# A change to a kernel

A Trainium2 kernel in Tile. Each change is traced through the code before it is run; then its result is given, and at the end why.

## The inputs

From the reference program:

~~~python
kernel_name = 'mk_xattn_ffn_d2_seqx_r8_8b9961'
~~~

The reference program's inputs, by name, type and shape:

~~~text
x: float32 [32, 64, 512]
ctx_4096: float32 [32, 64, 512]
mask_1x1xSxS2_ff0: float32 [1, 1, 64, 64]
L0_xattn_Wq_w: float32 [512, 512]
L0_xattn_Wq_b: float32 [512]
L0_xattn_Wk_w: float32 [512, 512]
L0_xattn_Wk_b: float32 [512]
L0_xattn_fn_w: float32 [512]
L0_xattn_qn_w: float32 [512]
L0_xattn_kn_w: float32 [512]
L0_ffn_c1_w: float32 [16, 512]
L0_ffn_c2_w: float32 [1792, 16]
L0_ffn_w1: float32 [1792, 512]
L0_ffn_w2t: float32 [1792, 512]
L1_xattn_Wq: float32 [4096, 512]
L1_xattn_Wk: float32 [1024, 512]
L1_xattn_Wv: float32 [1024, 512]
L1_xattn_Wo: float32 [512, 4096]
L1_xattn_q_norm_w: float32 [128]
L1_xattn_k_norm_w: float32 [128]
L1_ffn_weight: float32 [512, 512]
L1_ffn_bias: float32 [512]
L1_ffn_centroids: float32 [64, 512]
L1_ffn_assignments: int32 [512]
~~~

## The kernel

This version passes the check below. Parts that the changes do not touch are left out, as marked.

~~~python
from contextlib import ExitStack, contextmanager
import concourse.bass as bass
import concourse.tile as tile
from concourse import mybir
from concourse.masks import make_identity
from concourse._compat import with_exitstack
F32 = mybir.dt.float32
I32 = mybir.dt.int32
AF = mybir.ActivationFunctionType
ALU = mybir.AluOpType
AX = mybir.AxisListType
PSUM = bass.MemoryType.PSUM
P = 128
B = 32
S = 64
D = 512
C = D // P
NT = B * S // P
INTER = 1792
QW = 448
BLK = 32
NBQ = QW // BLK
HC = INTER // 2 // P
RANK = 16
G = 8
J = 4
HD = 128
NCL = 64
# ... lines 29 to 54 left out
):
    nc = tc.nc
    const = ctx.enter_context(tc.tile_pool(name="const", bufs=1))
    small = ctx.enter_context(tc.tile_pool(name="small", bufs=4))
    xpool = ctx.enter_context(tc.tile_pool(name="xpool", bufs=1))
    ident = const.tile([P, P], F32, name="ident")
    make_identity(nc, ident)
    ones = const.tile([P, 1], F32, name="ones")
    nc.vector.memset(ones, 1.0)
    eps5 = const.tile([P, 1], F32, name="eps5")
    nc.vector.memset(eps5, 1e-5)
    eps6 = const.tile([P, 1], F32, name="eps6")
    nc.vector.memset(eps6, 1e-6)
    down = const.tile([P, BLK], F32, name="down")
    nc.gpsimd.iota(
        down, pattern=[[-1, BLK]], base=BLK, channel_multiplier=0,
        allow_small_or_imprecise_dtypes=True,
    )
    XG = [xpool.tile([P, 4, D], F32, name=f"x_{i}", tag=f"x_{i}") for i in range(4)]
    X = [XG[t // 4][:, t % 4, :] for t in range(NT)]
    dram = ctx.enter_context(tc.tile_pool(name="dram", bufs=1, space=bass.MemoryType.DRAM))
    def ln_stats(mv, t):
        st = small.tile([P, 6], F32, name="st", tag="st")
        nc.vector.bn_stats(st, X[t])
        nc.vector.bn_aggr(mv, st)
    def ln_apply(xn, t, mean, rstd):
        nc.vector.tensor_scalar(xn, X[t], mean, rstd, ALU.subtract, ALU.mult)
    def layernorm(xn, t):
        mv = small.tile([P, 2], F32, name="mv", tag="mv")
        ln_stats(mv, t)
        rs = small.tile([P, 1], F32, name="rs", tag="rs")
        nc.scalar.activation(rs, mv[:, 1:2], AF.Sqrt, bias=eps5)
        nc.vector.reciprocal(rs, rs)
        ln_apply(xn, t, mv[:, 0:1], rs)
    def four_sums(eng, s, w11, w12, w21, w22, right, steps=(0, 1, 2, 3)):
        if right:
            pairs = ((w12, w11), (w22, s[0]), (w22, w12), (w21, s[1]))
        else:
            pairs = ((w21, w22), (s[0], w11), (w11, w21), (w12, s[1]))
        for k in steps:
            op = ALU.add if k == 0 and not right else ALU.subtract
            ins = eng.tensor_tensor(s[k], *pairs[k], op)
        return ins.ins
    ORDER = (1, 5, 6, 2, 7, 3, 4)
    UNUSED = {False: 2, True: 1}
    LEFT = {1: 0, 2: 1, 3: 7, 4: 3, 5: 4, 6: 5, 7: 6}
    RIGHT = {1: 0, 2: 2, 3: 3, 4: 7, 5: 4, 6: 5, 7: 6}
    def winograd(bank, mm, keep, put):
        b1 = bank()
        mm(1, b1, True)
        e1 = keep(0, b1)
        b2 = bank()
        mm(5, b2, True)
        e5 = keep(1, b2)
        mm(6, b1, False)
        u2 = keep(2, b1)
        b3 = bank()
        mm(2, b3, True)
        put(0, 0, b3, e1)
        mm(7, b1, False)
        put(1, 1, b1, e5)
        mm(3, b2, False)
        put(0, 1, b2, u2)
        mm(4, b1, False)
        put(1, 0, b1, None)
    def q_quarter(g, k):
        return wq1[g][:, 2 * (k % 2) : 2 * (k % 2) + 2, 256 * (k // 2) : 256 * (k // 2) + 256]
    def kv_quarter(p, k):
        return wkv1[2 * p + k % 2][:, 2 * (k // 2) : 2 * (k // 2) + 2, :]
    def o_quarter(g, k):
        return wo1[g][:, 2 * (k // 2) : 2 * (k // 2) + 2, 256 * (k % 2) : 256 * (k % 2) + 256]
    def kept(name, n):
        return [
            [dram.tile([P, 2, 256], F32, name=f"{name}_{g}_{k}", tag=f"{name}_{g}_{k}") for k in range(4)]
            for g in range(n)
        ]
    WQS, WKS, WOS = kept("wqs", G), kept("wks", G // 2), kept("wos", G)
    def transposed(ps, src):
        for c in range(C):
            nc.tensor.transpose(ps[:, c, :], src[:, c * P : (c + 1) * P], ident)
    with ExitStack() as l0:
        w1pool = l0.enter_context(tc.tile_pool(name="ffnw1", bufs=1, side="right"))
        C1R = w1pool.tile([P, C, 4, 32], F32, name="C1R")
        C2R = w1pool.tile([P, QW], F32, name="C2R")
        nc.vector.memset(C1R, 0.0)
        def place(n):
            return w1pool.tile([P, 2, QW], F32, name=n, tag=n)
        W1 = [[place(f"w1_{u}_{k}") for k in range(4)] for u in range(2)]
        for u in range(2):
            s = [place(f"w1s_{u}_{k}") for k in range(3)]
            W1[u] += [s[0], s[1], W1[u][UNUSED[True]], s[2]]
        prepool = l0.enter_context(tc.tile_pool(name="ffnprep", bufs=2, reuse_waits="tile"))
        W2S = [dram.tile([P, HC, 256], F32, name=f"w2s_{k}", tag=f"w2s_{k}") for k in range(4)]
        def prep(p, ps_t):
            xT = prepool.tile([P, C, 2 * P], F32, name=f"xT2_{p}", tag="xT2")
            for m in range(2):
                xn = prepool.tile([P, D], F32, name="xn2", tag="xn2")
                layernorm(xn, 2 * p + m)
                pt = ps_t.tile([P, C, P], F32, name="pt2", tag="pt")
                transposed(pt, xn)
                nc.scalar.copy(xT[:, :, m * P : (m + 1) * P], pt)
            pz = ps_t.tile([P, 2 * P], F32, name="pz", tag="pt")
            for c in range(C):
                nc.tensor.matmul(
                    pz, C1R[:, c].rearrange("p q r -> p (q r)"), xT[:, c, :],
                    start=c == 0, stop=c == C - 1,
                )
            z = prepool.tile([P, 2 * P], F32, name="z", tag="z", bufs=1)
            nc.scalar.copy(z, pz)
            return xT, z
        def sums(xT):
            q = [xT[:, 2 * k : 2 * k + 2, m * P : (m + 1) * P] for m in range(2) for k in range(2)]
            s = [prepool.tile([P, 2, P], F32, name=f"xs{k}", tag=f"xs{k}") for k in range(3)]
            q += [s[0], s[1], q[UNUSED[False]], s[2]]
            four_sums(nc.gpsimd, q[4:], *q[:4], False)
            return q
        with ExitStack() as pa:
            wpool = pa.enter_context(tc.tile_pool(name="l0w", bufs=1))
            wk = pa.enter_context(tc.tile_pool(name="l0work", bufs=2))
            ps_t = pa.enter_context(tc.tile_pool(name="ps_t", bufs=3, space=PSUM))
            ps_m = pa.enter_context(tc.tile_pool(name="ps_m", bufs=3, space=PSUM))
            ps_s = pa.enter_context(tc.tile_pool(name="ps_s", bufs=2, space=PSUM))
            WQ = wpool.tile([P, C, D], F32, name="WQ")
            WK = wpool.tile([P, C, D], F32, name="WK")
            bq = wpool.tile([P, D], F32, name="bq")
            bk = wpool.tile([P, D], F32, name="bk")
            fnb = wpool.tile([P, D], F32, name="fnb")
            colt = const.tile([P, 14], F32, name="colt")
            wqk = wpool.tile([P, C], F32, name="wqk")
            bmask = wpool.tile([P, P], F32, name="bmask")
# ... lines 185 to 187 left out
            def rows_of(i, ap):
                return ap[2 * i * P : (2 * i + 2) * P, :].rearrange("(a p) d -> p a d", p=P)
            def load_tokens(i):
                nc.sync.dma_start(XG[i // 2][:, 2 * (i % 2) : 2 * (i % 2) + 2, :], rows_of(i, x))
            def load_context(i):
                cn = wk.tile([P, 2, D], F32, name=f"cn_{i}", tag="cn", bufs=4)
                nc.sync.dma_start(cn, rows_of(i, cnat))
                return cn
            def load_turned(i):
                ct = wk.tile([P, C, 2 * P], F32, name=f"ct_{i}", tag="ct", bufs=2)
                nc.sync.dma_start(ct, cT[i // 2][:, :, 2 * P * (i % 2) : 2 * P * (i % 2 + 1)])
                return ct
            def norm_tokens(i, rs):
                mv = small.tile([P, 2, 2], F32, name="mv2", tag="mv2")
                for tt in range(2):
                    ln_stats(mv[:, tt, :], 2 * i + tt)
                nc.scalar.activation(rs, mv[:, :, 1], AF.Sqrt, bias=eps5)
                nc.vector.reciprocal(rs, rs)
                xn = wk.tile([P, 2, D], F32, name="xn", tag="xn")
                for tt in range(2):
                    ln_apply(xn[:, tt, :], 2 * i + tt, mv[:, tt, 0:1], rs[:, tt : tt + 1])
                return xn
            def norm_context(cn, rs):
                ss = small.tile([P, 2], F32, name="ss", tag="ss")
                for tt in range(2):
                    scr = wk.tile([P, D], F32, name="scr", tag="scr", bufs=1)
                    nc.scalar.activation(scr, cn[:, tt, :], AF.Square, accum_out=ss[:, tt : tt + 1])
                nc.scalar.activation(rs, ss, AF.Sqrt, bias=eps6, scale=1.0 / D)
                nc.vector.reciprocal(rs, rs)
            def norm(i, cn):
                rs = small.tile([P, 4], F32, name="rs4", tag="rs4")
                xn = norm_tokens(i, rs[:, 0:2])
                if i > 0:
                    norm_context(cn, rs[:, 2:4])
                return xn, rs
            def project(i, ct, xn, rs):
                kb = wk.tile([P, 2, D], F32, name=f"kb_{i}", tag="kb")
                qT = wk.tile([P, 2, C, P], F32, name=f"qT_{i}", tag="qT")
                sq = small.tile([P, 4], F32, name="sq4", tag="sq4")
                xT = wk.tile([P, 2, C, P], F32, name="xT", tag="xT")
                qb = wk.tile([P, 2, D], F32, name="qb", tag="qb", bufs=1)
                for tt in range(2):
                    pt = ps_t.tile([P, C, P], F32, name="pt", tag="pt")
# ... lines 231 to 235 left out
                for tt in range(2):
                    pk = ps_m.tile([P, D], F32, name="pk", tag="pm")
# ... lines 238 to 244 left out
                    scr = wk.tile([P, D], F32, name="scr", tag="scr", bufs=1)
                    nc.scalar.activation(scr, kb[:, tt, :], AF.Square, accum_out=sq[:, 2 + tt : 3 + tt])
                for tt in range(2):
                    pq = ps_m.tile([P, D], F32, name="pq", tag="pm")
# ... lines 249 to 251 left out
                    scr = wk.tile([P, D], F32, name="scr", tag="scr", bufs=1)
                    nc.scalar.activation(scr, qb[:, tt, :], AF.Square, accum_out=sq[:, tt : tt + 1])
                for tt in range(2):
                    pt = ps_t.tile([P, C, P], F32, name="ptq", tag="pt")
# ... lines 256 to 260 left out
            def attend0(i, cn, rs, kb, qT, sq):
                psc = ps_s.tile([P, 2, P], F32, name="psc", tag="psc")
                s1 = wk.tile([P, 2, P], F32, name="s1", tag="s1")
                for tt in range(2):
# ... lines 265 to 267 left out
                    pt = ps_t.tile([P, C, P], F32, name="ptk", tag="pt")
                    transposed(pt, kb[:, tt, :])
                    kT = wk.tile([P, C, P], F32, name="kT", tag="kT")
# ... lines 271 to 281 left out
                nm = small.tile([P, 2], F32, name="nm", tag="nm")
                nc.vector.tensor_reduce(nm, s1, AX.X, ALU.max, negate=True)
                sm = small.tile([P, 2], F32, name="sm", tag="sm")
# ... lines 285 to 290 left out
                pa_t = ps_t.tile([P, 2, P], F32, name="pa_t", tag="pt")
                for tt in range(2):
                    nc.tensor.transpose(pa_t[:, tt, :], s1[:, tt, :], ident)
                aT = wk.tile([P, 2, P], F32, name="aT", tag="aT")
                nc.scalar.copy(aT, pa_t)
                return (sm, aT), normed.ins
            def add_values(i, cn, sm, aT):
                for tt in range(2):
                    po = ps_m.tile([P, D], F32, name="po", tag="pm")
                    nc.tensor.matmul(po, aT[:, tt, :], cn[:, tt, :], start=True, stop=True)
                    xt = X[2 * i + tt]
                    nc.vector.scalar_tensor_tensor(xt, po, sm[:, tt : tt + 1], xt, ALU.mult, ALU.add)
            ct = {0: wk.tile([P, C, 2 * P], F32, name="ct_0", tag="ct", bufs=2)}
# ... lines 304 to 322 left out
            def started_behind(ins):
                n = len(nc.cur_bb.bb.instructions)
                yield
                for it in nc.cur_bb.bb.instructions[n:]:
                    if it.engine == mybir.EngineType.Pool:
                        tc.add_manual_dep(
                            it, ins.name,
                            mybir.DependencyInfo(mybir.DependencyClass.Sync, mybir.DependencyReason.DATA),
                        )
            def piece_of_w2(c):
                w = wpool.tile([P, 4, 256], F32, name=f"w2p_{c}", tag="w2p")
                s = wpool.tile([P, 3, 256], F32, name=f"w2t_{c}", tag="w2t")
                nc.sync.dma_start(w.rearrange("p (a b) d -> p a (b d)", a=2), w2[:, c : c + HC + 1 : HC, :])
                w = [w[:, k, :] for k in range(4)]
                s = [s[:, 0, :], s[:, 1, :], w[UNUSED[True]], s[:, 2, :]]
                def store():
                    for k in range(4):
                        nc.sync.dma_start(W2S[k][:, c, :], s[k])
                return lambda: four_sums(nc.gpsimd, s, *w, True), store
            NP = NT // 2
# ... lines 343 to 345 left out
            for i in range(NP + 2):
# ... lines 347 to 360 left out
                if 1 <= i < 5:
                    u, kk = (i - 1) // 2, (i - 1) % 2
                    for n in range(2):
                        nc.sync.dma_start(
                            W1[u][2 * kk + n],
                            w1[:, 2 * kk : 2 * kk + 2, (2 * u + n) * QW : (2 * u + n + 1) * QW],
# ... lines 367 to 380 left out
                if 1 <= i <= HC:
                    with started_behind(normed):
                        sum_up()
                        for n in range(*{3: (0, 2), 4: (2, 4), 5: (4, 6), 6: (6, 7), 7: (7, 8)}.get(i, (0, 0))):
                            w = W1[n // 4]
                            four_sums(nc.gpsimd, w[4:], *w[:4], True, (n % 4,))
            xT, z = prep(0, ps_t)
            xq = sums(xT)
        with ExitStack() as pb:
            wk = pb.enter_context(tc.tile_pool(name="ffnwork", bufs=2, reuse_waits="tile"))
            gpool = pb.enter_context(tc.tile_pool(name="ffng", bufs=1, reuse_waits="tile"))
            w2pool = pb.enter_context(
                tc.tile_pool(name="ffnw2", bufs=1, side="right", reuse_waits="tile")
            )
            ps_p = pb.enter_context(tc.tile_pool(name="ps_p", bufs=4, space=PSUM, reuse_waits="tile"))
            ps_t = pb.enter_context(tc.tile_pool(name="ps_t1", bufs=2, space=PSUM, reuse_waits="tile"))
            ps_i = pb.enter_context(tc.tile_pool(name="ps_i", bufs=1, space=PSUM, reuse_waits="tile"))
            W2 = [
                None if k == UNUSED[True] else w2pool.tile([P, HC, 256], F32, name=f"w2_{k}", tag=f"w2_{k}")
# ... lines 400 to 409 left out
            down_b = down[:, None, :].to_broadcast([P, 2 * NBQ, BLK])
            def chosen(z, u, m):
                pi = ps_i.tile([P, 2, 512], F32, name="pi", tag="pi")
                for n in range(2):
                    rows = slice(32 * (2 * u + n), 32 * (2 * u + n) + RANK)
                    with tc.high_priority(offset=100) if n == 1 else ExitStack():
                        nc.tensor.matmul(
                            pi[:, n, 0:QW], z[rows, m * P : (m + 1) * P], C2R[rows, :],
                            start=True, stop=True,
                        )
                pi = pi[:, :, 0:QW].rearrange("p n (a b) -> p n a b", b=BLK)
                mx = small.tile([P, 2, 2 * NBQ], F32, name="m", tag="m", bufs=2)
                nc.vector.tensor_reduce(mx[:, 0].rearrange("p (n a) -> p n a", n=2), pi, AX.X, ALU.max)
                e = wk.tile([P, 2 * NBQ, BLK], F32, name="e", tag="e", bufs=3)
                nc.vector.tensor_tensor(
                    e.rearrange("p (n a) b -> p n a b", n=2), pi,
                    mx[:, 0].rearrange("p (n a) -> p n a", n=2)[:, :, :, None].to_broadcast(
                        [P, 2, NBQ, BLK]
                    ),
                    ALU.is_equal,
                )
                nc.gpsimd.tensor_tensor(e, e, down_b, ALU.mult)
                nc.vector.tensor_reduce(mx[:, 1], e, AX.X, ALU.max)
                nc.vector.tensor_tensor(
                    e, e, mx[:, 1, :, None].to_broadcast([P, 2 * NBQ, BLK]), ALU.is_equal
                )
                return e.rearrange("p (n a) b -> p n (a b)", n=2)
            def front(xq, e, u):
                g = [gpool.tile([P, 2, QW], F32, name="g", tag="g", bufs=3) for m in range(2)]
                def mm(i, ps, first):
                    for c in range(2):
                        nc.tensor.matmul(
                            ps, xq[LEFT[i]][:, c, :], W1[u][RIGHT[i]][:, c, :],
                            start=first and c == 0, stop=c == 1, skip_group_check=True,
                        )
                def keep(n, ps):
                    h = wk.tile([P, QW], F32, name=f"hk{n}", tag="hk", bufs=3)
                    nc.scalar.copy(h, ps)
                    return h
                def put(m, n, ps, kept):
                    if (m, n) == (1, 1):
                        ps = keep(3, ps)
                    if kept is not None:
                        nc.vector.tensor_add(kept, ps, kept)
                        ps = kept
                    nc.vector.scalar_tensor_tensor(g[m][:, n, :], ps, 0.0, e[m][:, n], ALU.max, ALU.mult)
                winograd(lambda: ps_p.tile([P, QW], F32, name="ph", tag="pp"), mm, keep, put)
                return [t.rearrange("p n c -> p (n c)") for t in g]
            def turn(g, gq, u):
                for m in range(2):
                    gT = gpool.tile([P, HC, P], F32, name="gT", tag=f"gT{m}{u}")
                    for a, n in ((0, 4), (4, HC - 4)):
                        pt = ps_t.tile([P, n, P], F32, name="ptg", tag="pt")
                        for k in range(n):
                            nc.tensor.transpose(pt[:, k, :], g[m][:, (a + k) * P : (a + k + 1) * P], ident)
                        nc.scalar.copy(gT[:, a : a + n, :], pt)
                    gq[2 * m + u] = gT
            def back(p, gq, between=None):
                s = [gpool.tile([P, HC, P], F32, name=f"gs{k}", tag=f"gs{k}") for k in range(3)]
                q = gq + [s[0], s[1], gq[UNUSED[False]], s[2]]
                four_sums(nc.gpsimd, q[4:], *gq, False)
                def mm(i, ps, first):
                    for c in range(HC):
                        nc.tensor.matmul(
                            ps, q[LEFT[i]][:, c, :], W2[RIGHT[i]][:, c, :],
                            start=first and c == 0, stop=c == HC - 1, skip_group_check=True,
                        )
                    if i == ORDER[1] and between is not None:
                        between()
                def add(m, n, ps):
                    xq = X[2 * p + m][:, 256 * n : 256 * n + 256]
                    nc.vector.tensor_add(xq, xq, ps)
                def keep(n, ps):
                    add(*((0, 0), (1, 1), (0, 1))[n], ps)
                winograd(
                    lambda: ps_p.tile([P, 256], F32, name="po", tag="pp"), mm, keep,
                    lambda m, n, ps, kept: add(m, n, ps),
                )
            e = [chosen(z, 0, m) for m in range(2)]
            last = None
            for p in range(NP):
                if last is not None:
                    turn(last[1], last[0], 1)
                g = front(xq, e, 0)
                e = [chosen(z, 1, 0)]
                if last is None:
                    e.append(chosen(z, 1, 1))
                else:
                    back(p - 1, last[0], lambda: e.append(chosen(z, 1, 1)))
                if p + 1 < NP:
                    xT, z = prep(p + 1, ps_t)
                gq = [None] * 4
                turn(g, gq, 0)
                e_now = e
                if p + 1 < NP:
                    e = [chosen(z, 0, m) for m in range(2)]
                g = front(xq, e_now, 1)
                if p + 1 < NP:
                    xq = sums(xT)
                last = (gq, g)
            turn(last[1], last[0], 1)
            back(NP - 1, last[0])
    with ExitStack() as pc:
        wst = pc.enter_context(tc.tile_pool(name="l1w", bufs=1, side="right", reuse_waits="tile"))
        inputs = pc.enter_context(ExitStack())
        cpool = inputs.enter_context(tc.tile_pool(name="l1ctx", bufs=1, side="right", reuse_waits="tile"))
        wk = pc.enter_context(tc.tile_pool(name="l1work", bufs=2, reuse_waits="tile"))
        ps_j = pc.enter_context(tc.tile_pool(name="ps_j", bufs=3, space=PSUM, reuse_waits="tile"))
        ps_c = pc.enter_context(tc.tile_pool(name="ps_c", bufs=1, space=PSUM, reuse_waits="tile"))
        ps_v = pc.enter_context(tc.tile_pool(name="ps_v", bufs=1, space=PSUM, reuse_waits="tile"))
        ps_1 = pc.enter_context(tc.tile_pool(name="ps_1", bufs=2, space=PSUM, reuse_waits="tile"))
        msk = wk.tile([P, S], F32, name="msk", bufs=1)
# ... lines 522 to 524 left out
        wkc = wk.tile([P, 1], F32, name="wkc", bufs=1)
        nc.vector.tensor_mul(wkc, colt[:, 12:13], colt[:, 13:14])
        nc.vector.tensor_scalar(wkc, wkc, float(HD) ** -0.5, None, ALU.mult)
        ones32 = wk.tile([P, 32], F32, name="ones32", bufs=1)
        nc.vector.memset(ones32, 1.0)
        first_sums, context_sums, kv_products = [], [], []
        def load_weights(w_in, sums, n, T, right, tag, bufs):
            use = RIGHT if right else LEFT
            out = {
                i: wst.tile([P, 2, 256], F32, name=f"{tag}_{n}_{i}", tag=tag, bufs=bufs) for i in ORDER
# ... lines 535 to 548 left out
        def keep_sum(out, i, sums, n, right, last):
            k = (RIGHT if right else LEFT)[i] - 4
            if k >= 0:
                ins = nc.sync.dma_start(sums[n][k], out[i])
                tc.add_manual_dep(
                    ins.ins, last.ins.name,
                    mybir.DependencyInfo(mybir.DependencyClass.Sync, mybir.DependencyReason.DATA),
                    reason="stored after its use",
                )
        def bank():
            return ps_j.tile([P, 2, 256], F32, name="b", tag="pj")
        def products(out, lhs, rhs, first):
            for h in range(2):
                for c in range(2):
                    last = nc.tensor.matmul(
                        out[:, h, :], lhs(h, c), rhs(h, c),
                        start=first and h == 0 and c == 0, stop=c == 1, skip_group_check=True,
                    )
            return last
        def sbuf_keep(n, ps):
            e = wk.tile([P, 2, 256], F32, name=f"keep{n}", tag="keep", bufs=4)
            nc.scalar.copy(e, ps)
            return e
        def tokens(T):
            first = ExitStack() if T else tc.high_priority(offset=100)
            with first:
                return normed(T)
        def normed(T):
            xt = cpool.tile([P, C, 512], F32, name=f"xt_{T}", tag="xt")
            for a in range(4):
                xn = wk.tile([P, D], F32, name="xn1", tag="xn1")
                layernorm(xn, 4 * T + a)
                pt = ps_1.tile([P, C, P], F32, name="ptx", tag="p1")
# ... lines 582 to 585 left out
            s = [cpool.tile([P, 2, 256], F32, name=f"tx_{T}_{k}", tag=f"tx_{k}") for k in range(4)]
# ... lines 587 to 589 left out
        def context(T):
            ct = cpool.tile([P, C, 512], F32, name=f"ct_{T}", tag="ct")
            nc.sync.dma_start(ct, cT[T])
            v = ct.rearrange("p (h c) (t a k) -> p a h c t k", h=2, a=2, k=P)
            q = [v[:, a, h].rearrange("p c t k -> p t c k") for a in range(2) for h in range(2)]
            s = [cpool.tile([P, 2, 2, P], F32, name=f"sc_{T}_{k}", tag=f"sc_{k}") for k in range(4)]
            context_sums.append(four_sums(nc.gpsimd, s, *q, False))
            return q + s
        def project_kv(cts, gp, T):
            w = load_weights(kv_quarter, WKS, gp, T, True, "wkv", 6)
            kv = [wk.tile([P, 4, 2 * HD], F32, name=f"kv{k}", tag="kv", bufs=3) for k in range(2)]
            def mm(i, ps, first):
                last = products(ps, lambda h, c: cts[LEFT[i]][:, h, c, :], lambda h, c: w[i][:, c, :], first)
                kv_products.append(last.ins)
                if T == 0:
                    keep_sum(w, i, WKS, gp, True, last)
            def put(a, k, ps, kept):
                o = kv[k].rearrange("p (t a) c -> p a t c", a=2)[:, a]
                if kept is None:
                    nc.scalar.copy(o, ps)
                else:
                    nc.vector.tensor_add(o, ps, kept)
            winograd(bank, mm, sbuf_keep, put)
            return kv
        def project_q(xts, g, T):
            w = load_weights(q_quarter, WQS, g, T, False, "wq", 7)
            qT = wk.tile([P, 8, J, S], F32, name="qT1", tag="qT1", bufs=1)
            qsq = wk.tile([P, 8, J, S], F32, name="qsq", tag="qsq", bufs=1)
            def mm(i, ps, first):
                last = products(
                    ps, lambda h, c: w[i][:, c, h * HD : (h + 1) * HD],
                    lambda h, c: xts[RIGHT[i]][:, c, :], first,
                )
                if T == 0:
                    keep_sum(w, i, WQS, g, False, last)
            def quarter(t, hh, th):
                return t[:, 4 * th : 4 * th + 4, 2 * hh : 2 * hh + 2, :].rearrange("p b j t -> p j b t")
            def put(hh, th, ps, kept):
                o = quarter(qT, hh, th)
                ps = ps.rearrange("p j (b t) -> p j b t", t=S)
                if kept is None:
                    nc.scalar.copy(o, ps)
                else:
                    nc.vector.tensor_add(o, ps, kept.rearrange("p j (b t) -> p j b t", t=S))
                o = qT[:, 4 * th : 4 * th + 4, 2 * hh : 2 * hh + 2, :]
                nc.scalar.activation(
                    qsq[:, 4 * th : 4 * th + 4, 2 * hh : 2 * hh + 2, :], o, AF.Square
                )
            winograd(bank, mm, sbuf_keep, put)
            return qT, qsq
        def norms(kv, qsq):
            ksq = wk.tile([P, 4, HD], F32, name="ksq", tag="ksq", bufs=1)
            nc.scalar.activation(ksq, kv[:, :, 0:HD], AF.Square)
            ss = small.tile([P, 20], F32, name="ss20", tag="ss20")
            nc.vector.tensor_reduce(ss[:, 0:4], ksq, AX.X, ALU.add)
            pr = ps_1.tile([P, 512], F32, name="pr", tag="p1")
# ... lines 646 to 651 left out
            rt = wk.tile([P, 512], F32, name="rt", tag="rt", bufs=1)
            nc.scalar.activation(ss[:, 0:4], ss[:, 0:4], AF.Sqrt, bias=eps5, scale=1.0 / HD)
            nc.scalar.activation(rt, pr, AF.Sqrt, bias=eps5, scale=1.0 / HD)
            pt = ps_1.tile([P, 4, P], F32, name="prt", tag="p1")
# ... lines 656 to 663 left out
        def keys(kv, ss):
            kn = wk.tile([P, 4, HD], F32, name="kn", tag="ksq", bufs=1)
            nc.vector.tensor_mul(
                kn, kv[:, :, 0:HD], ss[:, 0:4, None].to_broadcast([P, 4, HD])
            )
            pt = ps_1.tile([P, 4, P], F32, name="ptk1", tag="p1")
            for a in range(4):
                nc.tensor.transpose(pt[:, a, :], kn[:, a, :], ident)
            kT = wk.tile([P, 512], F32, name="kT1", tag="kT1")
            nc.vector.tensor_scalar(kT, pt.rearrange("p a t -> p (a t)"), wkc, None, ALU.mult)
            return kT
        def softmax(h, qT, kT, ss):
            sc = ps_c.tile([P, 8, S], F32, name="sc", tag="sc")
# ... lines 677 to 685 left out
            pr = wk.tile([P, 8, S], F32, name="prob", tag="prob", bufs=3)
# ... lines 687 to 689 left out
            mx = small.tile([P, 2, 8], F32, name="mx", tag="mx")
# ... lines 691 to 695 left out
            def finish():
                nc.vector.tensor_reduce(mx[:, 1, :], pr, AX.X, ALU.add)
                nc.vector.reciprocal(mx[:, 1, :], mx[:, 1, :])
                nc.gpsimd.tensor_tensor(
                    pr, pr, mx[:, 1, :, None].to_broadcast([P, 8, S]), ALU.mult
                )
            return pr, finish
        def attend(oT, h, kv, pr):
            pt = ps_1.tile([P, 2, 2, P], F32, name="pta", tag="p1")
# ... lines 705 to 710 left out
            aT = wk.tile([P, 2, 2 * P], F32, name="aT1", tag="aT1", bufs=1)
            nc.scalar.copy(aT, pt.rearrange("p a b t -> p a (b t)"))
            pv = ps_v.tile([P, 2, 2, 2 * P], F32, name="pv", tag="pv")
# ... lines 714 to 723 left out
        def out_sums(oT):
            v = oT.rearrange("p (t a) (h c) k -> p a h t c k", a=2, h=2)
            q = [v[:, a, h] for a in range(2) for h in range(2)]
            s = [wk.tile([P, 2, 2, P], F32, name=f"so{k}", tag=f"so{k}", bufs=1) for k in range(4)]
            four_sums(nc.gpsimd, s, *q, False)
            return q + s
# ... lines 730 to 732 left out
            def mm(i, ps, first):
                last = products(ps, lambda h, c: ots[LEFT[i]][:, h, c, :], lambda h, c: w[i][:, c, :], first)
                if T == 0:
                    keep_sum(w, i, WOS, g, True, last)
            added = []
            def add(i, j, ps):
                added.append(nc.vector.tensor_add(xq[:, i, j], xq[:, i, j], ps).ins)
            def keep(n, ps):
                add(*((0, 0), (1, 1), (0, 1))[n], ps)
# ... lines 742 to 744 left out
        with tc.high_priority(offset=300):
# ... lines 746 to 751 left out
        last = None
        for n, (T, g) in enumerate(units):
# ... lines 754 to 760 left out
            oT = wk.tile([P, 4, J, P], F32, name="oT", tag="oT")
# ... lines 762 to 774 left out
        fpool = pc.enter_context(tc.tile_pool(name="l1ffn", bufs=1, side="right", reuse_waits="tile"))
        xT = [fpool.tile([P, C, P], F32, name=f"xT4_{t}") for t in range(NT)]
        WD = fpool.tile([P, C, D], F32, name="WD")
        CE = fpool.tile([P, C, NCL], F32, name="CE")
        bdb = wk.tile([P, D], F32, name="bdb", tag="rt", bufs=1)
        hits = fpool.tile([P, NCL], F32, name="hits")
        hit = fpool.tile([P, NT], F32, name="hit")
# ... lines 782 to 785 left out
        row = small.tile([NCL, 1], F32, name="row", tag="row", bufs=1)
# ... lines 787 to 789 left out
        asg_i = wk.tile([NCL, D], I32, name="asg_i", tag="prob", bufs=3)
        asg = wk.tile([NCL, D], F32, name="asg", tag="prob", bufs=3)
# ... lines 792 to 794 left out
        def clusters(t):
            xn = wk.tile([P, D], F32, name="xn1", tag="xn1")
            layernorm(xn, t)
            pt = ps_1.tile([P, C, P], F32, name="pt4", tag="p1")
            transposed(pt, xn)
            nc.scalar.copy(xT[t], pt)
            pl = ps_1.tile([P, NCL], F32, name="pl", tag="p1")
            for c in range(C):
                nc.tensor.matmul(pl, xT[t][:, c, :], CE[:, c, :], start=c == 0, stop=c == C - 1)
            nm = small.tile([P, 2], F32, name="nm4", tag="nm4")
            nc.vector.tensor_reduce(nm[:, 0:1], pl, AX.X, ALU.max)
            nc.vector.tensor_scalar(nm[:, 0:1], nm[:, 0:1], -10.0, None, ALU.mult)
            e = small.tile([P, NCL], F32, name="e4", tag="e4", bufs=2)
# ... lines 808 to 812 left out
        def dense(t):
            pd = ps_j.tile([P, D], F32, name="pd", tag="pj")
            for c in range(C):
                nc.tensor.matmul(pd, xT[t][:, c, :], WD[:, c, :], start=c == 0, stop=c == C - 1)
            y = wk.tile([P, D], F32, name="y", tag="keep", bufs=4)
            nc.vector.tensor_add(y, pd, bdb)
            nc.vector.scalar_tensor_tensor(y, y, hit[:, t : t + 1], X[t], ALU.mult, ALU.add)
            return y
        def choose(t, y):
            nc.vector.copy_predicated(X[t], rsel.bitcast(I32), y)
            nc.sync.dma_start(out[t * P : (t + 1) * P, :], X[t])
        EARLY = 4
# ... lines 825 to 830 left out
        pn = ps_1.tile([NCL, 1], F32, name="pn", tag="p1")
        nc.tensor.matmul(pn, hits, ones, start=True, stop=True)
        csel = small.tile([NCL, 1], F32, name="csel", tag="csel")
        nc.vector.tensor_scalar(csel, pn, 0.5, None, ALU.is_gt)
        cselb = small.tile([NCL, P], F32, name="cselb", tag="cselb", bufs=1)
        nc.vector.tensor_copy(cselb, csel.to_broadcast([NCL, P]))
        prs = ps_1.tile([P, D], F32, name="prs", tag="p1")
        nc.tensor.matmul(prs, cselb, asg, start=True, stop=True)
        rsel = wk.tile([P, D], F32, name="rsel", tag="ksq", bufs=1)
# ... lines 840 to 844 left out
def kernel(**inputs):
# ... lines 846 to 849 left out
    def rows(w):
        return w.T.reshape(-1, P, w.shape[0]).transpose(1, 0, 2)
    def by_chunk(v):
        return v.reshape(-1, P).T
# ... lines 854 to 889 left out
    for name, v in laid.items():
        v = np.ascontiguousarray(v)
        arrays[f"in_{name}"] = v
        args.append(
            nc.dram_tensor(f"in_{name}", v.shape, mybir.dt.from_np(v.dtype), kind="ExternalInput").ap()
        )
    args.append(nc.dram_tensor("out_0", (B * S, D), F32, kind="ExternalOutput").ap())
# ... lines 897 to 901 left out
~~~

## The check

Each version is built for the chip and then run in the instruction-level simulator with its race detector on. The run must end, and the outputs must be finite and agree with the reference within bounds. A version can fail by a data race, a semaphore race, a deadlock, NaN or inf, wrong values, a read of memory that it has not written, or a refusal by the build. The simulator fills memory that was never written with NaN and refuses most reads of bytes that still belong to an earlier tile. Tile gives a tile its slot at its first write; tiles of one tag take their slots in the order in which the code first writes them, while other ready work may be reordered; a deadlock over slots is found when the kernel is built. The race detector takes semaphore waits and drains, with what follows from them, as order. Queue order serves between TensorE's matmuls and transposes, except in the row-tile case below; on another engine it does not order a compute instruction's write after an earlier compute instruction's read, whatever the distance. It also counts as data races, when nothing orders them, two engines on one PSUM bank and 32-partition quadrant, reads included; two matmuls from different row tiles of one tiling mode into one bank and quadrant; and two Pool instructions in which different Q7 cores both read or both write the same 16 partitions, the cores being counted from each operand's start partition. A wait on an engine's compute instruction covers its earlier compute instructions. Most reads of SBUF or PSUM bytes last written under another tensor's name are refused, padding included.

## Change 1, to the kernel above

~~~diff
--- before.py
+++ after.py
@@ -70,6 +70,12 @@
         down, pattern=[[-1, BLK]], base=BLK, channel_multiplier=0,
         allow_small_or_imprecise_dtypes=True,
     )
+    downcol = const.tile([P, 1], F32, name="downcol")
+    for q in range(4):
+        nc.gpsimd.iota(
+            downcol[32 * q : 32 * q + 32, :], pattern=[[0, 1]], base=BLK, channel_multiplier=-1,
+            allow_small_or_imprecise_dtypes=True,
+        )
     XG = [xpool.tile([P, 4, D], F32, name=f"x_{i}", tag=f"x_{i}") for i in range(4)]
     X = [XG[t // 4][:, t % 4, :] for t in range(NT)]
     dram = ctx.enter_context(tc.tile_pool(name="dram", bufs=1, space=bass.MemoryType.DRAM))
@@ -137,18 +143,15 @@
         C1R = w1pool.tile([P, C, 4, 32], F32, name="C1R")
         C2R = w1pool.tile([P, QW], F32, name="C2R")
         nc.vector.memset(C1R, 0.0)
-        def place(n):
-            return w1pool.tile([P, 2, QW], F32, name=n, tag=n)
-        W1 = [[place(f"w1_{u}_{k}") for k in range(4)] for u in range(2)]
-        for u in range(2):
-            s = [place(f"w1s_{u}_{k}") for k in range(3)]
-            W1[u] += [s[0], s[1], W1[u][UNUSED[True]], s[2]]
+        W1 = [w1pool.tile([P, 2, 2 * QW], F32, name=f"w1_{k}", tag=f"w1_{k}") for k in range(4)]
+        w1s = [w1pool.tile([P, 2, 2 * QW], F32, name=f"w1s_{k}", tag=f"w1s_{k}") for k in range(3)]
+        W1 += [w1s[0], w1s[1], W1[UNUSED[False]], w1s[2]]
         prepool = l0.enter_context(tc.tile_pool(name="ffnprep", bufs=2, reuse_waits="tile"))
         W2S = [dram.tile([P, HC, 256], F32, name=f"w2s_{k}", tag=f"w2s_{k}") for k in range(4)]
         def prep(p, ps_t):
             xT = prepool.tile([P, C, 2 * P], F32, name=f"xT2_{p}", tag="xT2")
             for m in range(2):
-                xn = prepool.tile([P, D], F32, name="xn2", tag="xn2")
+                xn = prepool.tile([P, D], F32, name="xn2", tag="xn2", bufs=1)
                 layernorm(xn, 2 * p + m)
                 pt = ps_t.tile([P, C, P], F32, name="pt2", tag="pt")
                 transposed(pt, xn)
@@ -163,11 +166,37 @@
             nc.scalar.copy(z, pz)
             return xT, z
         def sums(xT):
-            q = [xT[:, 2 * k : 2 * k + 2, m * P : (m + 1) * P] for m in range(2) for k in range(2)]
+            q = [xT[:, 2 * k : 2 * k + 2, m * P : (m + 1) * P] for k in range(2) for m in range(2)]
             s = [prepool.tile([P, 2, P], F32, name=f"xs{k}", tag=f"xs{k}") for k in range(3)]
-            q += [s[0], s[1], q[UNUSED[False]], s[2]]
-            four_sums(nc.gpsimd, q[4:], *q[:4], False)
+            q += [s[0], s[1], q[UNUSED[True]], s[2]]
+            four_sums(nc.gpsimd, q[4:], *q[:4], True)
             return q
+        CHOICE = [dram.tile([4 * NBQ, 2 * P], F32, name=f"choice_{p}", tag=f"choice_{p}") for p in range(NT // 2)]
+        def first_largest(pi, e, choice, n):
+            w, k = n * QW, n * NBQ
+            mx = small.tile([P, k], F32, name=f"m{n}", tag=f"m{n}", bufs=2)
+            e4 = e.rearrange("p (n a b) -> p n a b", n=n, b=BLK)
+            pi = pi.rearrange("p n (a b) -> p n a b", b=BLK)
+            mx3 = mx.rearrange("p (n a) -> p n a", n=n)
+            nc.vector.tensor_reduce(mx3, pi, AX.X, ALU.max)
+            nc.vector.tensor_tensor(
+                e4, pi, mx3[:, :, :, None].to_broadcast([P, n, NBQ, BLK]), ALU.is_equal
+            )
+            e3 = e.rearrange("p (a b) -> p a b", b=BLK)
+            nc.gpsimd.tensor_tensor(e3, e3, down[:, None, :].to_broadcast([P, k, BLK]), ALU.mult)
+            nc.vector.tensor_reduce(choice, e3, AX.X, ALU.max)
+        def key_product(out, z, m, q):
+            rows = slice(32 * q, 32 * q + RANK)
+            nc.tensor.matmul(out, z[rows, m * P : (m + 1) * P], C2R[rows, :], start=True, stop=True)
+        def keep_choice(p, choices, ps_t):
+            pt = ps_t.tile([4 * NBQ, 2 * P], F32, name="ptc", tag="pt")
+            for m in range(2):
+                nc.tensor.transpose(pt[:, m * P : (m + 1) * P], choices[m], ident)
+            ct = prepool.tile([4 * NBQ, 2 * P], F32, name="choiceT", tag="choiceT", bufs=1)
+            nc.scalar.copy(ct, pt)
+            nc.sync.dma_start(CHOICE[p], ct)
+        def new_choices():
+            return [prepool.tile([P, 4 * NBQ], F32, name="choice", tag="choice", bufs=3) for _ in range(2)]
         with ExitStack() as pa:
             wpool = pa.enter_context(tc.tile_pool(name="l0w", bufs=1))
             wk = pa.enter_context(tc.tile_pool(name="l0work", bufs=2))
@@ -359,11 +388,12 @@
                         nc.sync.dma_start(C1R[:, :, q, 0:RANK], c1)
                         nc.sync.dma_start(C2R[32 * q : 32 * q + RANK, :], c2[:, q * QW : (q + 1) * QW])
                 if 1 <= i < 5:
-                    u, kk = (i - 1) // 2, (i - 1) % 2
-                    for n in range(2):
+                    cols_v = slice(QW * ((i - 1) // 2), QW * ((i - 1) // 2) + QW)
+                    for k in (2, 3) if i % 2 else (0, 1):
+                        h = 2 * QW * (k // 2)
                         nc.sync.dma_start(
-                            W1[u][2 * kk + n],
-                            w1[:, 2 * kk : 2 * kk + 2, (2 * u + n) * QW : (2 * u + n + 1) * QW],
+                            W1[k][:, :, cols_v],
+                            w1[:, 2 * (k % 2) : 2 * (k % 2) + 2, h + cols_v.start : h + cols_v.stop],
                         )
                 now = ready
                 if 0 < i < NP - 1:
@@ -382,18 +412,30 @@
                     with started_behind(normed):
                         sum_up()
                         for n in range(*{3: (0, 2), 4: (2, 4), 5: (4, 6), 6: (6, 7), 7: (7, 8)}.get(i, (0, 0))):
-                            w = W1[n // 4]
-                            four_sums(nc.gpsimd, w[4:], *w[:4], True, (n % 4,))
-            xT, z = prep(0, ps_t)
-            xq = sums(xT)
+                            w = [t[:, :, QW * (n // 4) : QW * (n // 4) + QW] for t in W1]
+                            four_sums(nc.gpsimd, w[4:], *w[:4], False, (n % 4,))
+                if i == 4:
+                    xT, z = prep(0, ps_t)
+                    choices = new_choices()
+                if 5 <= i <= NP:
+                    for q in range(2 * (i - 5), 2 * (i - 5) + 2):
+                        pi = ps_m.tile([P, 1, D], F32, name="pi0", tag="pm")[:, :, 0:QW]
+                        key_product(pi[:, 0], z, q // 4, q % 4)
+                        e = prepool.tile([P, QW], F32, name="e0", tag="e0", bufs=1)
+                        first_largest(pi, e, choices[q // 4][:, NBQ * (q % 4) : NBQ * (q % 4) + NBQ], 1)
+                if i == NP:
+                    keep_choice(0, choices, ps_t)
+                    xq = sums(xT)
+            xT, z = prep(1, ps_t)
+        PARTS = ((0, 4), (4, HC - 4))
         with ExitStack() as pb:
             wk = pb.enter_context(tc.tile_pool(name="ffnwork", bufs=2, reuse_waits="tile"))
             gpool = pb.enter_context(tc.tile_pool(name="ffng", bufs=1, reuse_waits="tile"))
             w2pool = pb.enter_context(
                 tc.tile_pool(name="ffnw2", bufs=1, side="right", reuse_waits="tile")
             )
-            ps_p = pb.enter_context(tc.tile_pool(name="ps_p", bufs=4, space=PSUM, reuse_waits="tile"))
-            ps_t = pb.enter_context(tc.tile_pool(name="ps_t1", bufs=2, space=PSUM, reuse_waits="tile"))
+            ps_p = pb.enter_context(tc.tile_pool(name="ps_p", bufs=3, space=PSUM, reuse_waits="tile"))
+            ps_t = pb.enter_context(tc.tile_pool(name="ps_t1", bufs=1, space=PSUM, reuse_waits="tile"))
             ps_i = pb.enter_context(tc.tile_pool(name="ps_i", bufs=1, space=PSUM, reuse_waits="tile"))
             W2 = [
                 None if k == UNUSED[True] else w2pool.tile([P, HC, 256], F32, name=f"w2_{k}", tag=f"w2_{k}")
@@ -407,64 +449,56 @@
                     if k < 4
                     else W2S[k - 4],
                 )
-            down_b = down[:, None, :].to_broadcast([P, 2 * NBQ, BLK])
-            def chosen(z, u, m):
-                pi = ps_i.tile([P, 2, 512], F32, name="pi", tag="pi")
-                for n in range(2):
-                    rows = slice(32 * (2 * u + n), 32 * (2 * u + n) + RANK)
-                    with tc.high_priority(offset=100) if n == 1 else ExitStack():
-                        nc.tensor.matmul(
-                            pi[:, n, 0:QW], z[rows, m * P : (m + 1) * P], C2R[rows, :],
-                            start=True, stop=True,
+            def spread_choice(p, u):
+                c0, n = PARTS[u]
+                t = wk.tile([P, 2, n, 2 * P], F32, name=f"ch{u}_{p}", tag=f"ch{u}", bufs=1)
+                d = CHOICE[p].rearrange("(i j b) t -> b i j t", i=2, b=4)
+                for b in range(4):
+                    for i in range(2):
+                        nc.sync.dma_start(
+                            t[32 * b : 32 * b + 32, i],
+                            d[b : b + 1, i, c0 : c0 + n].to_broadcast([32, n, 2 * P]),
                         )
-                pi = pi[:, :, 0:QW].rearrange("p n (a b) -> p n a b", b=BLK)
-                mx = small.tile([P, 2, 2 * NBQ], F32, name="m", tag="m", bufs=2)
-                nc.vector.tensor_reduce(mx[:, 0].rearrange("p (n a) -> p n a", n=2), pi, AX.X, ALU.max)
-                e = wk.tile([P, 2 * NBQ, BLK], F32, name="e", tag="e", bufs=3)
-                nc.vector.tensor_tensor(
-                    e.rearrange("p (n a) b -> p n a b", n=2), pi,
-                    mx[:, 0].rearrange("p (n a) -> p n a", n=2)[:, :, :, None].to_broadcast(
-                        [P, 2, NBQ, BLK]
-                    ),
-                    ALU.is_equal,
-                )
-                nc.gpsimd.tensor_tensor(e, e, down_b, ALU.mult)
-                nc.vector.tensor_reduce(mx[:, 1], e, AX.X, ALU.max)
-                nc.vector.tensor_tensor(
-                    e, e, mx[:, 1, :, None].to_broadcast([P, 2 * NBQ, BLK]), ALU.is_equal
-                )
-                return e.rearrange("p (n a) b -> p n (a b)", n=2)
-            def front(xq, e, u):
-                g = [gpool.tile([P, 2, QW], F32, name="g", tag="g", bufs=3) for m in range(2)]
+                return t
+            def chosen(z, m, choice):
+                pi = ps_i.tile([P, 4, 512], F32, name="pi", tag="pi")
+                for q in range(4):
+                    with tc.high_priority(offset=100) if q else ExitStack():
+                        key_product(pi[:, q, 0:QW], z, m, q)
+                e = wk.tile([P, 4 * QW], F32, name="e", tag="e", bufs=1)
+                for v in range(2):
+                    first_largest(
+                        pi[:, 2 * v : 2 * v + 2, 0:QW], e[:, 2 * QW * v : 2 * QW * v + 2 * QW],
+                        choice[:, 2 * NBQ * v : 2 * NBQ * v + 2 * NBQ], 2,
+                    )
+            def front(xq, gq, ch, u):
+                c0, n = PARTS[u]
+                def bank():
+                    return ps_p.tile([P, n, P], F32, name="ph", tag="pp")
                 def mm(i, ps, first):
-                    for c in range(2):
-                        nc.tensor.matmul(
-                            ps, xq[LEFT[i]][:, c, :], W1[u][RIGHT[i]][:, c, :],
-                            start=first and c == 0, stop=c == 1, skip_group_check=True,
-                        )
-                def keep(n, ps):
-                    h = wk.tile([P, QW], F32, name=f"hk{n}", tag="hk", bufs=3)
+                    for c in range(n):
+                        for d in range(2):
+                            nc.tensor.matmul(
+                                ps[:, c, :], W1[LEFT[i]][:, d, (c0 + c) * P : (c0 + c + 1) * P],
+                                xq[RIGHT[i]][:, d, :],
+                                start=first and c == 0 and d == 0, stop=d == 1, skip_group_check=True,
+                            )
+                def keep(k, ps):
+                    h = wk.tile([P, n, P], F32, name=f"hk{k}", tag="hk", bufs=4)
                     nc.scalar.copy(h, ps)
                     return h
-                def put(m, n, ps, kept):
-                    if (m, n) == (1, 1):
+                def put(i, m, ps, kept):
+                    if (i, m) == (1, 1):
                         ps = keep(3, ps)
                     if kept is not None:
-                        nc.vector.tensor_add(kept, ps, kept)
-                        ps = kept
-                    nc.vector.scalar_tensor_tensor(g[m][:, n, :], ps, 0.0, e[m][:, n], ALU.max, ALU.mult)
-                winograd(lambda: ps_p.tile([P, QW], F32, name="ph", tag="pp"), mm, keep, put)
-                return [t.rearrange("p n c -> p (n c)") for t in g]
-            def turn(g, gq, u):
-                for m in range(2):
-                    gT = gpool.tile([P, HC, P], F32, name="gT", tag=f"gT{m}{u}")
-                    for a, n in ((0, 4), (4, HC - 4)):
-                        pt = ps_t.tile([P, n, P], F32, name="ptg", tag="pt")
-                        for k in range(n):
-                            nc.tensor.transpose(pt[:, k, :], g[m][:, (a + k) * P : (a + k + 1) * P], ident)
-                        nc.scalar.copy(gT[:, a : a + n, :], pt)
-                    gq[2 * m + u] = gT
-            def back(p, gq, between=None):
+                        nc.vector.tensor_add(ps, ps, kept)
+                    g = gq[2 * m + i][:, c0 : c0 + n, :]
+                    nc.vector.scalar_tensor_tensor(
+                        g, ch[:, i, :, m * P : (m + 1) * P], downcol, ps, ALU.is_equal, ALU.mult
+                    )
+                    nc.scalar.activation(g, g, AF.Relu)
+                winograd(bank, mm, keep, put)
+            def back(p, gq, between):
                 s = [gpool.tile([P, HC, P], F32, name=f"gs{k}", tag=f"gs{k}") for k in range(3)]
                 q = gq + [s[0], s[1], gq[UNUSED[False]], s[2]]
                 four_sums(nc.gpsimd, q[4:], *gq, False)
@@ -474,8 +508,7 @@
                             ps, q[LEFT[i]][:, c, :], W2[RIGHT[i]][:, c, :],
                             start=first and c == 0, stop=c == HC - 1, skip_group_check=True,
                         )
-                    if i == ORDER[1] and between is not None:
-                        between()
+                    between(i)
                 def add(m, n, ps):
                     xq = X[2 * p + m][:, 256 * n : 256 * n + 256]
                     nc.vector.tensor_add(xq, xq, ps)
@@ -485,30 +518,36 @@
                     lambda: ps_p.tile([P, 256], F32, name="po", tag="pp"), mm, keep,
                     lambda m, n, ps, kept: add(m, n, ps),
                 )
-            e = [chosen(z, 0, m) for m in range(2)]
+            ch = {(0, u): spread_choice(0, u) for u in range(2)}
             last = None
             for p in range(NP):
+                more = p + 1 < NP
+                gq = [
+                    gpool.tile([P, HC, P], F32, name="gT", tag=f"gT{m}{i}") for m in range(2) for i in range(2)
+                ]
+                front(xq, gq, ch.pop((p, 0)), 0)
+                if more:
+                    if p:
+                        xT, z = prep(p + 1, ps_t)
+                    choices = new_choices()
+                    chosen(z, 0, choices[0])
+                def between(i):
+                    if i == ORDER[1]:
+                        chosen(z, 1, choices[1])
+                    if i == ORDER[4]:
+                        keep_choice(p + 1, choices, ps_t)
+                        ch[p + 1, 0] = spread_choice(p + 1, 0)
                 if last is not None:
-                    turn(last[1], last[0], 1)
-                g = front(xq, e, 0)
-                e = [chosen(z, 1, 0)]
-                if last is None:
-                    e.append(chosen(z, 1, 1))
+                    back(p - 1, last, between if more else lambda i: None)
                 else:
-                    back(p - 1, last[0], lambda: e.append(chosen(z, 1, 1)))
-                if p + 1 < NP:
-                    xT, z = prep(p + 1, ps_t)
-                gq = [None] * 4
-                turn(g, gq, 0)
-                e_now = e
-                if p + 1 < NP:
-                    e = [chosen(z, 0, m) for m in range(2)]
-                g = front(xq, e_now, 1)
-                if p + 1 < NP:
+                    between(ORDER[1])
+                    between(ORDER[4])
+                front(xq, gq, ch.pop((p, 1)), 1)
+                if more:
+                    ch[p + 1, 1] = spread_choice(p + 1, 1)
                     xq = sums(xT)
-                last = (gq, g)
-            turn(last[1], last[0], 1)
-            back(NP - 1, last[0])
+                last = gq
+            back(NP - 1, last, lambda i: None)
     with ExitStack() as pc:
         wst = pc.enter_context(tc.tile_pool(name="l1w", bufs=1, side="right", reuse_waits="tile"))
         inputs = pc.enter_context(ExitStack())
~~~

### Trace

1. Hunks in order.
- `downcol` [128,1] is written by four Pool iotas on 32-partition slices.
- W1 becomes seven [P,2,896] tiles. `xn2` goes to bufs=1.
- `sums` takes right-hand order. `CHOICE` is added in DRAM. New prepool tags are `choice` x3, `choiceT` x1 and `e0` x1.
- The `w1` loads and the `range(...)` sums are re-sliced.
- Pair 0 is prepared at i==4 and its choices are taken at i=5..8, in `ps_m` tag `pm`.
- The `pb` pools become `ps_p` 3, `ps_t` 1 and `ps_i` 1 x 4 banks.
- `spread_choice` adds `ch0` and `ch1`. `chosen` uses one `e` of 4*QW. `front` writes gT directly with `hk` x4. `turn` and tag `g` go. The pair loop is reordered.

2. `downcol`: local row r of each slice gets 32 - r, and `down` column b holds 32 - b. The values match. The four slices cover 128 partitions before `scalar_tensor_tensor` reads them. Slice q=1 starts at partition 32, so by start-partition counting cores 0 and 1 write partitions 32..63, while cores 2 and 3 write those partitions in the `down` iota. The bytes differ, so there is no data dependency to order the pair. Whether the builder adds a wait here is not visible. This stays open as a possible race.

3. W1 blocks: index k holds inter half k//2 and D half k%2, that is a11, a12, a21, a22. i=1 loads k=2,3 columns 0:448, i=2 loads k=0,1 of the same columns, and i=3,4 load 448:896. Sums n=0..3 begin at i=3 and n=4..7 at i=5, after their loads. Left form writes `s[2]` into index 2 after step 0 read it. `W1[UNUSED[False]]` is index 2, so this closes.

4. `sums`: the order is (k,m) = b11, b12, b21, b22. Right form writes index 1 in step 2, after step 0 read it. `RIGHT` uses 0, 2, 3, 7, 4, 5, 6 and never a clobbered original. Correct.

5. Choice mapping: the column is 14q+a, and q=2i,2i+1 gives 28i + 4j + b. `"(i j b) t -> b i j t"` gives the same, and inter row 896i+128j+p has block 28i+4j+p//32. The destination `t[32b:32b+32, i]` is [32,n,256], as is the broadcast source. The 56 rows of `ptc` are all written by two transposes into columns 0:128 and 128:256. Values agree.

6. PSUM in `pb`: 3 + 1 + 4 = 8 banks, which fits. Could row tiles 0, 32, 64 and 96 meet in one bank? `pi[:, q, 0:QW]` has a 2 KiB stride, one bank per q. `pi0` takes a fresh `pm` slot per q, and a reused slot waits for its VectorE readers. Closed by the release.

7. `front` flags: n=4, the first product clears the bank at c=0,d=0, c=1..3 meet clear bits and overwrite, and d=1 adds. The in-place `tensor_add(ps, ps, kept)` touches b3 and b2 only after their last product. For b1 at (1,1), `keep(3, ps)` moves the sum to SBUF first, so mm(4) still adds to an intact bank. Each VectorE instruction has at most one PSUM tensor. Legal.

8. Space in `pb`, bytes per partition, new version:
- `xpool`: 4 x 8192 = 32768.
- `w1pool`: C1R 2048 + C2R 1792 + 7 x 7168 = 54016. Running 86784.
- `prepool`: xT2 8192, xn2 2048, z 1024, xs 6144, choice 3 x 224 = 672, choiceT 1024, e0 1792; sum 20896. Running 107680.
- `gpool`: gT 4 x 3584 + gs 3 x 3584 = 25088. Running 132768.
- `ffnwork`: ch0 8192, ch1 6144, e 7168, hk 4 x 2048 = 8192; sum 29696. Running 162464.
- `w2pool`: 7 x 7168 = 50176. Running 212640.
The Trainium skill's SBUF page gives about 208 KiB usable on trn2, 224 less 16 of descriptor scratch. That leaves a few hundred bytes at most for `const` and `small`. `ident` alone is 512, `down` 128, `cselb` 512, `e4` 512, and most of the four-deep small tags are 128 each. With roughly 4.3 KB for both pools the total is near 216960, about 4 KB over.

9. Does this count contradict the passing version? There `ffnwork` was 3 x 3584 + 3 x 1792 = 16128, `gpool` 25088 + 10752 = 35840 and `prepool` 19456. The sum is 32768+54016+19456+35840+16128+50176 = 208384; with about 4352 for const and small it is 212736, just under the about 208 KiB. The count agrees with a kernel packed up to that limit. The change adds 13568 in `ffnwork`, removes 10752 in `gpool` and adds 1440 in `prepool`, 4256 net. The spare does not cover it.

10. `pa`, as a cross-check: 86784 + 20896 + printed `l0w` tiles 30224 + printed `l0work` tiles 71680 = 209584, plus about 4320 gives 213904, also over. A smaller scratch set in the left-out lines of `kernel` would change the limit; that cannot be seen.

11. Slots of gT: `gpool.tile([P, HC, P], ..., tag=f"gT{m}{i}")` has one slot. At p=1 `front(xq, gq, ..., 0)` first writes `gq[0]` before `back(0, last, ...)` reads pair 0's tile in the same slot. Could back(0) run ahead? Its `po` tiles share tag `pp` with three slots, first written after front's three `ph` banks. b3 is released only after put(0,0), which waits for gT00, which waits for back(0)'s products, which wait for a `pp` slot. The loop is closed: a deadlock if the space were granted. In the old order `turn(g, gq, 0)` came after `back`.

12. Other lifetimes: `choice` with three slots holds two live tiles. `ch0` is refilled after front(p,0) read it and `ch1` after front(p,1). `e0` is serial. These close.

13. Weighing: two severe faults stand, both at build. The space overrun is met when the pools are placed, in `pa` already or on entering `pb`, before the slot cycle of pair 1. The slot cycle follows if the limit is large enough for these pools. The Pool iota overlap is only possible and comes later, in simulation. The forecast is a refusal for lack of SBUF space, with deadlock as the close alternative.

Verdict before the run: the build refuses it (chance of passing: 4 in 100).

### Result

The version was refused by the build.

~~~text
ValueError: Not enough space for pool "l0work" with 70 kb per partition, max_allocated=0 in MemoryType.SB. There was 68.9375 kb per partition left
  Pool allocated at kernel.py:202
  line 937, in kernel: tile_kernel(tc, *args)
~~~

## Trying a fix

Step 10: `l0work` asks 71680 bytes and 70592 are left, 1088 short, because `prepool` gained 1440. Step 8's `pb` overrun, about 4.1 KB, and step 11's `gT` cycle lie behind it. Step 2's doubt about the offset iotas is set aside too: one full iota replaces them.

~~~diff
--- before.py
+++ after.py
@@ -72,9 +72,11 @@
     )
     downcol = const.tile([P, 1], F32, name="downcol")
-    for q in range(4):
-        nc.gpsimd.iota(
-            downcol[32 * q : 32 * q + 32, :], pattern=[[0, 1]], base=BLK, channel_multiplier=-1,
-            allow_small_or_imprecise_dtypes=True,
-        )
+    nc.gpsimd.iota(
+        downcol, pattern=[[0, 1]], base=BLK, channel_multiplier=-1,
+        allow_small_or_imprecise_dtypes=True,
+    )
+    for q in range(1, 4):
+        dq = downcol[32 * q : 32 * q + 32, :]
+        nc.vector.tensor_scalar(dq, dq, 32.0 * q, None, ALU.add)
     XG = [xpool.tile([P, 4, D], F32, name=f"x_{i}", tag=f"x_{i}") for i in range(4)]
     X = [XG[t // 4][:, t % 4, :] for t in range(NT)]
@@ -422,5 +424,5 @@
                         pi = ps_m.tile([P, 1, D], F32, name="pi0", tag="pm")[:, :, 0:QW]
                         key_product(pi[:, 0], z, q // 4, q % 4)
-                        e = prepool.tile([P, QW], F32, name="e0", tag="e0", bufs=1)
+                        e = wk.tile([P, QW], F32, name="e0", tag="scr", bufs=1)
                         first_largest(pi, e, choices[q // 4][:, NBQ * (q % 4) : NBQ * (q % 4) + NBQ], 1)
                 if i == NP:
@@ -466,8 +468,8 @@
                     with tc.high_priority(offset=100) if q else ExitStack():
                         key_product(pi[:, q, 0:QW], z, m, q)
-                e = wk.tile([P, 4 * QW], F32, name="e", tag="e", bufs=1)
                 for v in range(2):
+                    e = wk.tile([P, 2 * QW], F32, name="e", tag="e", bufs=1)
                     first_largest(
-                        pi[:, 2 * v : 2 * v + 2, 0:QW], e[:, 2 * QW * v : 2 * QW * v + 2 * QW],
+                        pi[:, 2 * v : 2 * v + 2, 0:QW], e,
                         choice[:, 2 * NBQ * v : 2 * NBQ * v + 2 * NBQ], 2,
                     )
@@ -526,5 +528,4 @@
                     gpool.tile([P, HC, P], F32, name="gT", tag=f"gT{m}{i}") for m in range(2) for i in range(2)
                 ]
-                front(xq, gq, ch.pop((p, 0)), 0)
                 if more:
                     if p:
@@ -537,5 +538,4 @@
                     if i == ORDER[4]:
                         keep_choice(p + 1, choices, ps_t)
-                        ch[p + 1, 0] = spread_choice(p + 1, 0)
                 if last is not None:
                     back(p - 1, last, between if more else lambda i: None)
@@ -543,4 +543,7 @@
                     between(ORDER[1])
                     between(ORDER[4])
+                front(xq, gq, ch.pop((p, 0)), 0)
+                if more:
+                    ch[p + 1, 0] = spread_choice(p + 1, 0)
                 front(xq, gq, ch.pop((p, 1)), 1)
                 if more:
~~~

Sharing `scr` removes 1792 bytes from `prepool`, so `pa` fits with 704 spare. The halved `e` saves 3584 more, leaving `pb` about 1.2 KB by the message's figures. `back` now reads pair p-1 before `front` of pair p takes its `gT` slots, and `ch0` is refilled after its last reader. Every one-slot tag is then released in code order. Left-out lines remain the main risk, with a race unseen so far. Chance of passing: 70 in 100.

The patched version passed the check.

The pass confirms that the pools fit and that the patched order builds; the patched version was not run on a chip. The patch cures the overrun and keeps the direct write of `gT`. It gives up `front(p, 0)` ahead of `back(p - 1, ...)`, and one `e` buffer now serves both halves in turn. No run tested the reordering alone, so step 11's cycle stays unproven.

## Why change 1 failed

The deciding rule is that all pools alive together must fit in a partition. It comes from the size of SBUF, for which the Trainium skill's SBUF page gives about 208 KiB usable. Before the change, a `prepool` of 19456 bytes left room for the first stage's unchanged `l0w` and `l0work`. W1 is neutral: seven tiles of 7168 bytes take what fourteen of 3584 took.

On a chip. The build refuses this version, so no program exists and nothing reaches a chip.

The trace in hindsight. Step 10 decided it. Its estimated overrun of about 1,000 bytes compares with a true 1088. The "roughly 4.3 KB" was an estimate.

Step 8's second overrun, in the FFN stage, was never reached by the failing build. The patched version takes 1792 bytes from `prepool` and 3584 from `e` there, 5376 together, more than the excess of about 4.1 KB. Step 11's slot cycle was not reached either; the patched version reads pair p-1 in `back` before `front` first writes the next `gT` tiles. As for step 2's doubt, the patched version replaces the offset iotas.

To carry over. When a change adds tiles to a pool that stays open across stages, add up each stage's live pools in bytes, the earliest stage included, and not only the stage the change rewrites. When a producer is moved ahead of the reader of its previous tile, count the tag's slots too.
